# Sharing the high-part rounding of the MoE expert weights between the Scalar and Vector engines

A Trainium2 kernel in raw Bass, reviewed for correctness before it was run.

## The reference

~~~python
import numpy as np
import jax
import jax.numpy as jnp
def _softmax(x, axis=-1):
    return jax.nn.softmax(x, axis=axis)
def _gelu(x):
    return jax.nn.gelu(x, approximate=True)
def _silu(x):
    return jax.nn.silu(x)
def _sigmoid(x):
    return jax.nn.sigmoid(x)
def _layernorm(x, axis=-1, eps=1e-05):
    m = jnp.mean(x, axis=axis, keepdims=True)
    v = jnp.var(x, axis=axis, keepdims=True)
    return (x - m) / jnp.sqrt(v + eps)
def _scatter_add(tgt, idx, src, axis=0):
    return tgt.at[idx].add(src)
def _segment_sum(src, seg, n):
    return jax.ops.segment_sum(src, seg, n)
kernel_name = 'mk_flamingo_gated_d1_seqx_r4_ce8df3'
def setup_inputs(seed: int=0):
    np.random.seed(seed)
    _w = jnp.asarray
    def _rec_inputs():
        import jax
        import jax.numpy as jnp
        _rk = jax.random.key(seed)
        x = 4.136e-05 + 0.9999 * jax.random.normal(jax.random.fold_in(_rk, 1), (4, 512, 512), jnp.float32)
        _lenS = 512 - jax.random.randint(jax.random.fold_in(_rk, 7), (4,), 0, max(1, 512 // 4) + 1, jnp.int32)
        _lenS2 = 512 - jax.random.randint(jax.random.fold_in(_rk, 8), (4,), 0, max(1, 512 // 4) + 1, jnp.int32)
        _ctx_1024P = jax.random.normal(jax.random.fold_in(_rk, 11), (4, 16, 256), jnp.float32)
        _ctx_1024c = jax.random.dirichlet(jax.random.fold_in(_rk, 511), 0.3 * jnp.ones((16,), jnp.float32), (4, 512))
        _ctx_1024t = jnp.einsum('bsk,bkd->bsd', _ctx_1024c, _ctx_1024P)
        _ctx_1024t = _ctx_1024t * jax.lax.rsqrt(jnp.mean(jnp.square(_ctx_1024t)) + 1e-12) * 0.953939
        ctx_1024 = -0.000292821 + 1.00034 * (_ctx_1024t + 0.3 * jax.random.normal(jax.random.fold_in(_rk, 611), (4, 512, 256), jnp.float32))
        _g = jax.random.normal(jax.random.fold_in(_rk, 9001), (2, 1), jnp.float32)
        _g = jnp.sign(_g) * jnp.maximum(jnp.abs(_g), 1.0) + (_g == 0) * 1.0
        g_xattn = _g[0]
        g_ffn = _g[1]
        return (x, ctx_1024, g_xattn, g_ffn)
    x, ctx_1024, g_xattn, g_ffn = _rec_inputs()
    def _L0_xattn_setup():
        import jax, jax.numpy as jnp
        import numpy as np
        import math
        B, L, DM = (2, 512, 256)
        DS, DC, EXP = (16, 4, 2)
        DI = EXP * DM
        DR = math.ceil(DM / 16)
        DT_MIN, DT_MAX, DT_FLOOR = (0.001, 0.1, 0.0001)
        def _ssm_forward(hidden_states, z, in_proj_w, conv_w, conv_b, x_proj_w, dt_proj_w, dt_proj_b, A_log, D):
            b = hidden_states.shape[0]
            x = jnp.einsum('ed,bld->bel', in_proj_w, hidden_states)
            xp = jnp.pad(x, ((0, 0), (0, 0), (DC - 1, 0)))
            xc = jax.lax.conv_general_dilated(xp, conv_w[:, None, :], window_strides=(1,), padding='VALID', dimension_numbers=('NCH', 'OIH', 'NCH'), feature_group_count=DI)
            u = jax.nn.silu(xc + conv_b[None, :, None])
            x_dbl = jnp.einsum('ke,bel->bkl', x_proj_w, u)
            dt_lo = x_dbl[:, :DR]
            Bm = x_dbl[:, DR:DR + DS]
            Cm = x_dbl[:, DR + DS:]
            delta = jax.nn.softplus(jnp.einsum('er,brl->bel', dt_proj_w, dt_lo) + dt_proj_b[None, :, None])
            A = -jnp.exp(A_log)
            def step(state, xs):
                d_t, B_t, C_t, u_t = xs
                dA = jnp.exp(d_t[..., None] * A)
                state = state * dA + (d_t * u_t)[..., None] * B_t[:, None, :]
                y_t = jnp.einsum('ben,bn->be', state, C_t)
                return (state, y_t)
            xs = (jnp.moveaxis(delta, -1, 0), jnp.moveaxis(Bm, -1, 0), jnp.moveaxis(Cm, -1, 0), jnp.moveaxis(u, -1, 0))
            state0 = jnp.zeros((b, DI, DS), delta.dtype)
            _, ys = jax.lax.scan(step, state0, xs)
            y = jnp.moveaxis(ys, 0, -1)
            y = y + D[None, :, None] * u
            y = y * jax.nn.silu(z)
            return jnp.swapaxes(y, 1, 2)
        key = jax.random.key(seed)
        ks = jax.random.split(key, 8)
        hidden_states = jax.random.normal(ks[0], (B, L, DM), jnp.float32)
        z = jax.random.normal(ks[1], (B, DI, L), jnp.float32)
        in_proj_w = jax.random.normal(ks[2], (DI, DM), jnp.float32) * DM ** (-0.5)
        conv_w = jax.random.normal(ks[3], (DI, DC), jnp.float32) * DC ** (-0.5)
        conv_b = jnp.zeros((DI,), jnp.float32)
        x_proj_w = jax.random.normal(ks[4], (DR + 2 * DS, DI), jnp.float32) * DI ** (-0.5)
        dt_std = DR ** (-0.5)
        dt_proj_w = jax.random.uniform(ks[5], (DI, DR), jnp.float32, -dt_std, dt_std)
        dt = jnp.exp(jax.random.uniform(ks[6], (DI,), jnp.float32) * (math.log(DT_MAX) - math.log(DT_MIN)) + math.log(DT_MIN))
        dt = jnp.clip(dt, DT_FLOOR)
        dt_proj_b = dt + jnp.log(-jnp.expm1(-dt))
        A_log = jnp.log(jnp.broadcast_to(jnp.arange(1, DS + 1, dtype=jnp.float32), (DI, DS)))
        D = jnp.ones((DI,), jnp.float32)
        return dict(hidden_states=hidden_states, z=z, in_proj_w=in_proj_w, conv_w=conv_w, conv_b=conv_b, x_proj_w=x_proj_w, dt_proj_w=dt_proj_w, dt_proj_b=dt_proj_b, A_log=A_log, D=D)
    _L0_xattn_all = _L0_xattn_setup()
    _L0_xattn_in = {k: v for k, v in _L0_xattn_all.items() if k in ('in_proj_w', 'conv_w', 'conv_b', 'x_proj_w', 'dt_proj_w', 'dt_proj_b', 'A_log', 'D')}
    del _L0_xattn_all
    def _L0_ffn_setup():
        import jax, jax.numpy as jnp
        import numpy as np
        from jax import lax
        H = 512
        I = 352
        E = 16
        TOP_K = 6
        IS = 2 * I
        def _swiglu(x, w13_, w2_):
            gu = x @ w13_.T
            g, u = jnp.split(gu, 2, axis=-1)
            return jax.nn.silu(g) * u @ w2_.T
        key = jax.random.key(seed)
        ks = jax.random.split(key, 6)
        return {'hidden_states': jax.random.normal(ks[0], (1, 512, H), jnp.float32), 'gate_w': jax.random.normal(ks[1], (E, H), jnp.float32) * 0.02, 'w13': jax.random.normal(ks[2], (E, 2 * I, H), jnp.float32) * 0.02, 'w2': jax.random.normal(ks[3], (E, H, I), jnp.float32) * 0.02, 'sw13': jax.random.normal(ks[4], (2 * IS, H), jnp.float32) * 0.02, 'sw2': jax.random.normal(ks[5], (H, IS), jnp.float32) * 0.02}
    _L0_ffn_all = _L0_ffn_setup()
    _L0_ffn_in = {k: v for k, v in _L0_ffn_all.items() if k in ('gate_w', 'w13', 'w2', 'sw13', 'sw2')}
    del _L0_ffn_all
    return {'x': x, 'ctx_1024': ctx_1024, 'g_xattn': g_xattn, 'g_ffn': g_ffn, 'L0_xattn_in_proj_w': _L0_xattn_in['in_proj_w'], 'L0_xattn_conv_w': _L0_xattn_in['conv_w'], 'L0_xattn_conv_b': _L0_xattn_in['conv_b'], 'L0_xattn_x_proj_w': _L0_xattn_in['x_proj_w'], 'L0_xattn_dt_proj_w': _L0_xattn_in['dt_proj_w'], 'L0_xattn_dt_proj_b': _L0_xattn_in['dt_proj_b'], 'L0_xattn_A_log': _L0_xattn_in['A_log'], 'L0_xattn_D': _L0_xattn_in['D'], 'L0_ffn_gate_w': _L0_ffn_in['gate_w'], 'L0_ffn_w13': _L0_ffn_in['w13'], 'L0_ffn_w2': _L0_ffn_in['w2'], 'L0_ffn_sw13': _L0_ffn_in['sw13'], 'L0_ffn_sw2': _L0_ffn_in['sw2']}
def reference(x, ctx_1024, g_xattn, g_ffn, L0_xattn_in_proj_w, L0_xattn_conv_w, L0_xattn_conv_b, L0_xattn_x_proj_w, L0_xattn_dt_proj_w, L0_xattn_dt_proj_b, L0_xattn_A_log, L0_xattn_D, L0_ffn_gate_w, L0_ffn_w13, L0_ffn_w2, L0_ffn_sw13, L0_ffn_sw2):
    import jax
    import jax.numpy as jnp
    def _L0_xattn_ref(hidden_states, z, in_proj_w, conv_w, conv_b, x_proj_w, dt_proj_w, dt_proj_b, A_log, D):
        import jax, jax.numpy as jnp
        import numpy as np
        import math
        B, L, DM = (2, 512, 256)
        DS, DC, EXP = (16, 4, 2)
        DI = EXP * DM
        DR = math.ceil(DM / 16)
        DT_MIN, DT_MAX, DT_FLOOR = (0.001, 0.1, 0.0001)
        def _ssm_forward(hidden_states, z, in_proj_w, conv_w, conv_b, x_proj_w, dt_proj_w, dt_proj_b, A_log, D):
            b = hidden_states.shape[0]
            x = jnp.einsum('ed,bld->bel', in_proj_w, hidden_states)
            xp = jnp.pad(x, ((0, 0), (0, 0), (DC - 1, 0)))
            xc = jax.lax.conv_general_dilated(xp, conv_w[:, None, :], window_strides=(1,), padding='VALID', dimension_numbers=('NCH', 'OIH', 'NCH'), feature_group_count=DI)
            u = jax.nn.silu(xc + conv_b[None, :, None])
            x_dbl = jnp.einsum('ke,bel->bkl', x_proj_w, u)
            dt_lo = x_dbl[:, :DR]
            Bm = x_dbl[:, DR:DR + DS]
            Cm = x_dbl[:, DR + DS:]
            delta = jax.nn.softplus(jnp.einsum('er,brl->bel', dt_proj_w, dt_lo) + dt_proj_b[None, :, None])
            A = -jnp.exp(A_log)
            def step(state, xs):
                d_t, B_t, C_t, u_t = xs
                dA = jnp.exp(d_t[..., None] * A)
                state = state * dA + (d_t * u_t)[..., None] * B_t[:, None, :]
                y_t = jnp.einsum('ben,bn->be', state, C_t)
                return (state, y_t)
            xs = (jnp.moveaxis(delta, -1, 0), jnp.moveaxis(Bm, -1, 0), jnp.moveaxis(Cm, -1, 0), jnp.moveaxis(u, -1, 0))
            state0 = jnp.zeros((b, DI, DS), delta.dtype)
            _, ys = jax.lax.scan(step, state0, xs)
            y = jnp.moveaxis(ys, 0, -1)
            y = y + D[None, :, None] * u
            y = y * jax.nn.silu(z)
            return jnp.swapaxes(y, 1, 2)
        return _ssm_forward(hidden_states, z, in_proj_w, conv_w, conv_b, x_proj_w, dt_proj_w, dt_proj_b, A_log, D)
    def _L0_ffn_ref(hidden_states, gate_w, w13, w2, sw13, sw2):
        import jax, jax.numpy as jnp
        import numpy as np
        from jax import lax
        H = 512
        I = 352
        E = 16
        TOP_K = 6
        IS = 2 * I
        def _swiglu(x, w13_, w2_):
            gu = x @ w13_.T
            g, u = jnp.split(gu, 2, axis=-1)
            return jax.nn.silu(g) * u @ w2_.T
        B, S, Hd = hidden_states.shape
        x = hidden_states.reshape(-1, Hd)
        T = x.shape[0]
        scores = jax.nn.softmax(x @ gate_w.T, axis=-1)
        topk_w, topk_ids = lax.top_k(scores, TOP_K)
        topk_w = topk_w / (topk_w.sum(-1, keepdims=True) + 1e-20)
        combine = jnp.einsum('tk,tke->te', topk_w, jax.nn.one_hot(topk_ids, E, dtype=topk_w.dtype))
        def body(acc, ew):
            w13_e, w2_e, c_e = ew
            y = _swiglu(x, w13_e, w2_e)
            return (acc + c_e[:, None] * y, None)
        out, _ = lax.scan(body, jnp.zeros_like(x), (w13, w2, combine.T))
        out = out + _swiglu(x, sw13, sw2)
        return out.reshape(B, S, Hd)
    x = x + jnp.tanh(g_xattn[0]) * _L0_xattn_ref(ctx_1024, _layernorm(x, axis=-1), L0_xattn_in_proj_w, L0_xattn_conv_w, L0_xattn_conv_b, L0_xattn_x_proj_w, L0_xattn_dt_proj_w, L0_xattn_dt_proj_b, L0_xattn_A_log, L0_xattn_D)
    x = x + jnp.tanh(g_ffn[0]) * _L0_ffn_ref(_layernorm(x, axis=-1), L0_ffn_gate_w, L0_ffn_w13, L0_ffn_w2, L0_ffn_sw13, L0_ffn_sw2)
    return x
_drawn_inputs = setup_inputs
def setup_inputs(seed=0):
    import zlib
    import numpy as np
    out = dict(_drawn_inputs(seed))
    spreads = {'L0_xattn_conv_b': (0.0, 0.28), 'L0_xattn_D': (1.0, 0.2)}
    factors = {'L0_xattn_dt_proj_w': 6.688,
     'L0_xattn_dt_proj_b': 2.936,
     'L0_ffn_gate_w': 4.422,
     'L0_ffn_w13': 3.558,
     'L0_ffn_w2': 3.566}
    for name, (base, spread) in spreads.items():
        noise = np.random.default_rng([zlib.crc32(name.encode()), seed]).standard_normal(out[name].shape)
        drawn = base * np.exp(spread * noise) if base else spread * noise
        out[name] = jnp.asarray(drawn.astype(out[name].dtype))
    for name, factor in factors.items():
        out[name] = (out[name] * factor).astype(out[name].dtype)
    return out
~~~

## The kernel before

This version passed the check below.

Parts that the change does not touch are left out, as marked.

~~~python
from contextlib import ExitStack
import concourse.bass as bass
from concourse import mybir
F32 = mybir.dt.float32
F32R = mybir.dt.float32r
I32 = mybir.dt.int32
U32 = mybir.dt.uint32
ALU = mybir.AluOpType
ACT = mybir.ActivationFunctionType
AX = mybir.AxisListType
P = 128
NB, L, H = 4, 512, 512
DM, DI, DS, DR, DC = 256, 512, 16, 16, 4
J = DI // P
TC = L // P
KC = DM // P
E, TOPK, I = 16, 6, 352
NX = E + 2
HK = H // P
IP = 384
IK = IP // P
WCOLS = HK * 2 * I + IK * H
W2AT = HK * 2 * I
ROW = H + NX + 2
TOKENS = NB * L
TT = TOKENS // P
NS = 2 * TT
NR = TOPK * TT + E
NT = NS + NR
LISTS = TT * TOPK // 4
PEELED = 7
AHEAD = 5
DTP, BP, CP, XP = 0, 32, 64, 80
LN_EPS = 1e-5
PE_WORK = {0: [("inproj", "pre", 0)], 1: [("inproj", "pre", 1)],
           2: [("inproj", "pre", 2), ("yt", "epi", 0)], 3: [("inproj", "pre", 3), ("yt", "epi", 1)],
           4: [("yt", "epi", 2), ("yt", "epi", 3)], 7: [("xproj", "pre", 0), ("xlt", "epi", 0)],
           8: [("dt", "pre", 0), ("dt", "pre", 1)], 9: [("dt", "pre", 2), ("dt", "pre", 3)],
           10: [("bt", "pre", 0), ("xlt", "epi", 1)], 11: [("xlt", "epi", 2), ("xlt", "epi", 3)],
           12: [("dut", "pre", 0), ("gate", "epi", 0)], 13: [("dut", "pre", 1)], 14: [("dut", "pre", 2)],
           15: [("dut", "pre", 3)]}
ACT_WORK = {1: [("inproj", "pre", 0)], 2: [("inproj", "pre", 1)], 3: [("inproj", "pre", 2)], 4: [("inproj", "pre", 3)],
            6: [("rstd", "both", 0)], 7: [("silu", "pre", 0), ("siluz", "own", 0)],
            8: [("xproj", "pre", 0), ("xlt", "epi", 0)], 10: [("softplus", "pre", 0)],
            11: [("bt", "pre", 0), ("xlt", "epi", 1)], 12: [("xlt", "epi", 2), ("xlt", "epi", 3)],
            13: [("dut", "pre", 0), ("gate", "epi", 0)], 14: [("dut", "pre", 1)], 15: [("dut", "pre", 2), ("dut", "pre", 3)]}
DVE_WORK = {0: [("y", "epi", 0)], 1: [("inproj", "pre", 0), ("yz", "epi", 0)], 2: [("inproj", "pre", 1), ("yt", "epi", 0)],
            3: [("inproj", "pre", 2), ("yt", "epi", 1)], 4: [("inproj", "pre", 3), ("yt", "epi", 2), ("yt", "epi", 3)],
            5: [("stats2", "epi", 0), ("stats", "own", 0)], 6: [("nmr", "own", 0), ("norm", "epi", 0)],
            8: [("dt", "pre", 0), ("dt", "pre", 1)], 9: [("dt", "pre", 2), ("dt", "pre", 3)],
            11: [("delta", "pre", 0)], 12: [("gate", "epi", 0), ("delta", "pre", 1)], 13: [("delta", "pre", 2)],
            14: [("delta", "pre", 3)], 15: [("gate", "epi", 1)]}
SP_WORK = {0: [("load", "pre", 0)], 5: [("norm", "epi", 0)], 8: [("xproj", "pre", 0), ("xrow", "pre", 0)],
           15: [("gate", "epi", 0)]}
BANK_USES = [(kind, i) for n in sorted(PE_WORK) for kind, whose, i in PE_WORK[n]]
USES = tuple(len(BANK_USES[k::2]) for k in range(2))
def use(kind, i, q):
    at = BANK_USES.index((kind, i))
    late = 2 if kind in ("yt", "xlt", "gate") else 0
    return at % 2, (q + late) * USES[at % 2] + at // 2
def batch_steps(work, b):
    first, last = isinstance(b, int) and b < 1, isinstance(b, int) and b >= NB - 1
    scanned = not isinstance(b, int) or 0 <= b < NB
    out = []
    for n in range(DS):
        if scanned:
            out.append(("step", b, n))
        for kind, whose, i in work.get(n, ()):
            if whose == "pre":
                out.append(("skip" if last else kind, b + 1, (kind, i) if last else i))
            elif whose == "epi":
                out.append(("skip" if first else kind, b - 1, (kind, i) if first else i))
            elif scanned or (whose == "both" and not (isinstance(b, int) and b < 0)):
                out.append((kind, b, i))
        if scanned:
            out.append(("rest", b, n))
    return out
def stage_a(eng, work, handlers, between=None, after_scans=None):
    def run(b):
# ... lines 80 to 85 left out
    run(0)
    with eng.Fori(1, NB - 1) as b:
        run(b)
    run(NB - 1)
# ... lines 90 to 92 left out
def mamba_moe(nc, x, ctxT, g_x, g_f, inT, convw, convb, xpT, dtwT, dtb, alog, dvec,
              gateT, wall, ident_d, iota_d, tri_d, ones_d, reset_d, steps_d, tile_d, ids_d, trash_d, out):
    rows_d = nc.dram_tensor("token_rows", (TOKENS + P, ROW), F32, kind="Internal").ap()
    acc_d = nc.dram_tensor("sums", (TOKENS + P, H), F32, kind="Internal").ap()
    list_d = nc.dram_tensor("token_lists", (P * NR, 1), I32, kind="Internal").ap()
    c_d = nc.dram_tensor("c_rows", (NB, DS, L), F32, kind="Internal").ap()
# ... lines 99 to 101 left out
    with ExitStack() as ctx:
        def alloc(stack, name, shape, dt=F32):
            return stack.enter_context(nc.sbuf_tensor(name, shape, dt))
        def sem(name):
            return ctx.enter_context(nc.semaphore(name))
        banks = [ctx.enter_context(nc.psum_tensor(f"bank{i}", [P, 512], F32)) for i in range(8)]
# ... lines 108 to 184 left out
        mem.close()
        wraw = alloc(ctx, "wraw", [P, WCOLS])
        wh = alloc(ctx, "wh", [P, 2 * WCOLS], F32R)
        wl = alloc(ctx, "wl", [P, 2 * WCOLS], F32R)
        xh = alloc(ctx, "xh", [P, 2, H], F32R)
        xl = alloc(ctx, "xl", [P, 2, H], F32R)
# ... lines 191 to 195 left out
        ys = alloc(ctx, "ys", [P, 4, H])
        meta = alloc(ctx, "meta", [P, 3, NT], I32)
        gid = alloc(ctx, "gid", [P, 4], I32)
        aid = alloc(ctx, "aid", [P, 4], I32)
# ... lines 200 to 264 left out
        exp_done = sem("exp_done")
        raw_in = sem("raw_in")
        wh_done = sem("wh_done")
        wl_done = sem("wl_done")
        gathered = sem("gathered")
# ... lines 270 to 293 left out
        al_done = sem("al_done")
        down_done = sem("down_done")
        ys_done = sem("ys_done")
        added = sem("added")
        pad_done = sem("pad_done")
        GATE_STEPS = 15
        N_CONST = 13
        N_PLAN = 8
        PLAN_STEPS = 22
        def at_least(eng, s, v):
            if isinstance(v, int) and v <= 0:
                return
            eng.wait_ge(s, v)
        waited = {e: sem(f"waited_{e}") for e in ("sp", "act", "dve", "pe", "pool")}
        def apart(eng, s, v, who):
            at_least(eng, s, v)
            if not isinstance(v, int):
                eng.sem_inc(waited[who], 1)
        def tile_groups(eng):
            return eng.value_load(fours[0:1, 0:1], min_val=(NS + E) // 4, max_val=NT // 4)
        def tiles_but_12(eng):
            return eng.value_load(fours[0:1, 1:2], min_val=NS + E - 12, max_val=NT - 12)
        block = ctx.enter_context(nc.Block())
        @block.sync
        def _(sp):
            consts = [(ident, ident_d), (iota16, iota_d), (inw, inT.rearrange("(k p) e -> p k e", p=P)),
# ... lines 320 to 323 left out
                      (gx, g_x.partition_broadcast(P)), (gf, g_f.partition_broadcast(P))]
            with nc.allow_non_contiguous_dma(reason="per-channel vectors of 512 values"):
                for dst, src in consts:
                    sp.dma_start(dst[:], src).then_inc(const_in, 16)
# ... lines 328 to 331 left out
            def load(q, _):
                if not (isinstance(q, int) and q == 0):
                    bank, m = use("inproj", 3, q - 1)
                    apart(sp, full[bank], m + 1, "sp")
                sp.dma_start(ctxt[:], ctxT[bass.ds(q, 1)].rearrange("a (k p) t -> p (a k) t", p=P)).then_inc(ctx_in, 16)
            def xrow_(q, _):
                if not (isinstance(q, int) and q < 2):
                    apart(sp, base_stored, 16 * q, "sp")
                    apart(sp, norm_done, TC * (q - 1), "sp")
# ... lines 341 to 352 left out
            def step(b, n):
                if n + 3 < DS:
                    c_row(b, n + 3)
                elif not (isinstance(b, int) and b == NB - 1):
                    c_row(b + 1, n + 3 - DS)
            def norm(b, _):
# ... lines 359 to 370 left out
            def fetch(e):
                at_least(sp, wl_done, e)
                sp.dma_start(wraw[:], wall[bass.ds(e, 1)].rearrange("a p c -> p (a c)")).then_inc(raw_in, 16)
            def first_weights():
                sp.wait_ge(summed, NB * DS * J)
# ... lines 376 to 384 left out
            sp.dma_start(ids[:, NS:NT], list_d.rearrange("(p t) a -> p (t a)", p=P)).then_inc(ids_in, 16)
            with sp.Fori(3, NX) as e:
                fetch(e)
            apart(sp, added, 16 * (tiles_but_12(sp) + 12), "sp")
# ... lines 389 to 391 left out
        def _(act):
# ... lines 393 to 397 left out
            def evacuate(stage, i, q, dst, cols, parts=P):
                bank, m = use(stage, i, q)
                apart(act, full[bank], m + 1, "act")
                nc.scalar.copy(dst, misc[bank][0:parts, 0:cols]).then_inc(gone[bank], 1)
            def rstd_(b, _):
                own = not (isinstance(b, int) and b == NB)
                before = not (isinstance(b, int) and b == 0)
                if own:
                    apart(act, stats_done, b + 1, "act")
# ... lines 407 to 416 left out
            def inproj(q, j):
                at_least(act, conv_done, DC * (J * (q - 1) + j + 1) if not (isinstance(q, int) and q == 0) else 0)
                evacuate("inproj", j, q, xpad[:, j, 3:3 + L], L)
            def silu(q, _):
# ... lines 421 to 429 left out
                                         ACT.Silu, bias=nmr[:, j:j + 1], scale=rstd[:, j:j + 1]).then_inc(siluz_done, 1)
            def xproj(q, _):
                at_least(act, cd_stored, 16 * q)
                if not (isinstance(q, int) and q == 0):
                    bank, m = use("bt", 0, q - 1)
                    act.wait_ge(full[bank], m + 1)
                evacuate("xproj", 0, q, xd[:], L, XP)
            def bt(q, _):
                evacuate("bt", 0, q, btn[:].rearrange("p c n -> p (c n)"), TC * DS)
            def softplus(q, _):
                for j in range(J):
                    apart(act, nv_done, J * q + j + 1, "act")
                    nc.scalar.activation(du[:, j, :], du[:, j, :], ACT.Exp).then_inc(se_done, 1)
                at_least(act, st_done, 3 * J * q)
                for j in range(J):
                    apart(act, se_done, J * q + j + 1, "act")
                    nc.scalar.activation(sw[:, j, :], du[:, j, :], ACT.Ln, bias=one[:]).then_inc(sw_done, 1)
            def dut(q, j):
                bank, m = use("dut", j, q)
                apart(act, full[bank], m + 1, "act")
                nc.scalar.copy(duT[:, bass.ds(q % 2, 1), :, j * P:(j + 1) * P].rearrange("p a c t -> p (a c) t"),
                               misc[bank][:].rearrange("p (c t) -> p c t", t=P)).then_inc(gone[bank], 1)
            def step(b, n):
                if n == 0:
                    bank, m = use("dut", 3, b)
                    act.wait_ge(gone[bank], m + 1)
                    at_least(act, g_done, DS * b)
                    nc.scalar.copy(btc[:], btn[:]).then_inc(btc_done, 1)
                    apart(act, btc_done, b + 1, "act")
                    bank, m = use("dut", 2, b)
                    apart(act, gone[bank], m + 1, "act")
                    apart(act, delta_done, J * (b + 1), "act")
                apart(act, turned, J * (b * DS + n - 1), "act")
                for t in range(TC):
                    g = nc.scalar.activation(gt[:, n % 2, t, :], duT[:, bass.ds(b % 2, 1), t, :].rearrange("p a t -> p (a t)"),
                                             ACT.Copy, scale=btc[:, t, n:n + 1])
                g.then_inc(g_done, 1)
                for j in range(J):
                    apart(act, scanned, (b * DS + n - 1) * J + j + 1, "act")
                    nc.scalar.activation(dA[:, j, :], delta[:, bass.ds(b % 2, 1), j, :].rearrange("p a t -> p (a t)"),
                                         ACT.Exp, scale=aneg[:, j, n:n + 1]).then_inc(dA_done, 1)
            def xlt(b, t):
                evacuate("xlt", t, b, xlT[:, t, :, :].rearrange("p k m -> p (k m)"), H)
            def gate(b, _):
                bank, m = use("gate", 0, b)
                act.wait_ge(gone[bank], m + 1)
                nc.scalar.activation(ex[:], lgs[:], ACT.Exp).then_inc(exp_done, 1)
            def split_high(e, t):
                half = bass.ds((e % 2) * WCOLS, WCOLS)
                apart(act, raw_in, 16 * (e + 1), "act")
                apart(act, down_done, t, "act")
                nc.scalar.copy(wh[:, half], wraw[:]).then_inc(wh_done, 1)
            def first_weights():
                act.wait_ge(summed, NB * DS * J)
                split_high(0, 0)
            act.wait_ge(setup_dve, 2)
            stage_a(act, ACT_WORK, {"rstd": rstd_, "inproj": inproj, "silu": silu, "siluz": siluz, "xproj": xproj, "bt": bt,
                                    "softplus": softplus, "dut": dut, "step": step, "xlt": xlt, "gate": gate},
                    after_scans=first_weights)
            def x_high(t, s):
                act.wait_ge(xt_turned, t + 1)
                at_least(act, up_done, t - 1)
                nc.scalar.copy(xh[:, s, :], banks[0][:]).then_inc(xh_done, 1)
            def gate_up(t, s):
                act.wait_ge(up_done, t + 1)
                at_least(act, am_done, t - 1)
                nc.scalar.activation(sg[:, s, :], banks[1 + 2 * s][:, 0:I], ACT.Silu).then_inc(sg_done, 1)
            def a_high(t, s):
                act.wait_ge(am_turned, t + 1)
                at_least(act, down_done, t - 1)
                nc.scalar.copy(ah[:, s, :], banks[5][:, 0:IP]).then_inc(ah_done, 1)
            def y_out(t, s, slot):
                apart(act, down_done, t + 1, "act")
                apart(act, added, 16 * (t - 3), "act")
                nc.scalar.copy(ys[:, bass.ds(slot, 1), :].rearrange("p a h -> p (a h)"), banks[6 + s][:]).then_inc(ys_done, 1)
            def next_weights(t):
                e = act.value_load(meta[0:1, 2, bass.ds(t, 1)], min_val=0, max_val=NX - 1)
                with act.If(e > 0):
                    split_high(e, t)
            act.wait_ge(rows_stored, 16 * (NB + 1))
            act.wait_ge(base_stored, 16 * (NB + 1))
            x_high(0, 0)
            x_high(1, 1)
            split_high(1, 0)
            gate_up(0, 0)
            for t in range(1, PEELED):
                a_high(t - 1, (t - 1) % 2)
                x_high(t + 1, (t + 1) % 2)
                gate_up(t, t % 2)
                y_out(t - 1, (t - 1) % 2, (t - 1) % 4)
            act.wait_ge(meta_ready, 1)
            groups = tile_groups(act)
            with act.Fori(PEELED // 2, 2 * groups - 1) as i:
                for k in (1, 2):
                    t, s = 2 * i + k, k % 2
                    a_high(t - 1, 1 - s)
                    x_high(t + 1, 1 - s)
                    gate_up(t, s)
                    y_out(t - 1, 1 - s, (t - 1) % 4)
                    next_weights(t)
            last = tiles_but_12(act) + 11
            a_high(last - 1, 0)
            gate_up(last, 1)
            y_out(last - 1, 0, 2)
            next_weights(last)
            a_high(last, 1)
            y_out(last, 1, 3)
        @block.gpsimd
        def _(pool):
            def step(b, n):
                pool.wait_ge(crow_in[n % 4], 16 * (b * (DS // 4) + n // 4 + 1))
                for j in range(J):
                    i = (b * DS + n) * J + j
                    pool.wait_ge(scanned, i + 1)
                    at_least(pool, summed, i - 3)
                    nc.gpsimd.tensor_tensor(hc[:, j, :], hs[:, j, :], crow[:, n % 4, :], ALU.mult).then_inc(hc_done, 1)
            stage_a(pool, {}, {"step": step})
            def split_low(e):
                half = bass.ds((e % 2) * WCOLS, WCOLS)
                apart(pool, wh_done, e + 1, "pool")
                nc.gpsimd.tensor_tensor(wl[:, half], wraw[:], wh[:, half], ALU.subtract).then_inc(wl_done, 1)
            def gather(t, s, rows=TOKENS + P):
                apart(pool, xt_turned, t - 3, "pool")
                apart(pool, cc_done, t - 3, "pool")
                apart(pool, gathered, 16 * t, "pool")
                nc.gpsimd.tensor_copy(gid[:, s:s + 1], ids[:, bass.ds(t, 1)]).then_inc(gid_done, 1)
                apart(pool, gid_done, t + 1, "pool")
                pool.indirect_dma_start(xt[:, s, :], None, rows_d[0:rows, :], bass.IndirectOffsetOnAxis(ap=gid[:, s:s + 1], axis=0)).then_inc(gathered, 16)
            def add(t, s):
                apart(pool, ys_done, t + 1, "pool")
                apart(pool, added, 16 * t, "pool")
                nc.gpsimd.tensor_copy(aid[:, s:s + 1], ids[:, bass.ds(t, 1)]).then_inc(aid_done, 1)
                apart(pool, aid_done, t + 1, "pool")
                pool.indirect_dma_start(acc_d[:, :], bass.IndirectOffsetOnAxis(ap=aid[:, s:s + 1], axis=0), ys[:, s, :], None,
                                        compute_op=ALU.add).then_inc(added, 16)
            def list_tokens(i, k):
                apart(pool, listed, 16 * 4 * i, "pool")
                nc.gpsimd.tensor_copy(cur[:], posi[:, bass.ds(i * 4, 4)]).then_inc(cur_done, 1)
                apart(pool, cur_done, i + 1, "pool")
                for c in range(4):
                    pool.indirect_dma_start(list_d[:, :], bass.IndirectOffsetOnAxis(ap=cur[:, c:c + 1], axis=0),
                                            own[:, 4 * k + c:4 * k + c + 1], None).then_inc(listed, 16)
            def next_weights(t):
                e = pool.value_load(meta[0:1, 2, bass.ds(t, 1)], min_val=0, max_val=NX - 1)
                with pool.If(e > 0):
                    split_low(e)
            pool.wait_ge(summed, NB * DS * J)
            pool.wait_ge(plan_in, 16 * N_PLAN)
            pool.wait_ge(rows_stored, 16 * NB)
            for t in range(4):
                gather(t, t, (NB - 1) * L)
            split_low(0)
            pool.wait_ge(rows_stored, 16 * (NB + 1))
            pool.wait_ge(base_stored, 16 * (NB + 1))
            pool.wait_ge(blank_in, 16)
            gather(4, 0)
            split_low(1)
            for t in range(8):
                gather(t + AHEAD, (t + AHEAD) % 4)
                add(t, t % 4)
                if t == 0:
                    pool.wait_ge(pos_ready, 1)
                list_tokens(t, t % 4)
            pool.wait_ge(meta_ready, 1)
            with pool.Fori(2, LISTS // 4) as i:
                for k in range(4):
                    gather(4 * i + k + AHEAD, (k + AHEAD) % 4)
                    next_weights(4 * i + k)
                    add(4 * i + k, k)
                    list_tokens(4 * i + k, k)
            for t in range(LISTS, LISTS + 4):
                if t + AHEAD == NS:
                    pool.wait_ge(ids_in, 16)
                gather(t + AHEAD, (t + AHEAD) % 4)
                next_weights(t)
                add(t, t % 4)
            groups = tile_groups(pool)
            with pool.Fori(LISTS // 4 + 1, groups - 2) as i:
                for k in range(4):
                    gather(4 * i + k + AHEAD, (k + AHEAD) % 4)
                    next_weights(4 * i + k)
                    add(4 * i + k, k)
            rest = tiles_but_12(pool) + 4
            for k in range(8):
                if k + AHEAD < 8:
                    gather(rest + k + AHEAD, (k + AHEAD) % 4)
                next_weights(rest + k)
                add(rest + k, k % 4)
        @block.vector
        def _(dve):
# ... lines 620 to 629 left out
            def stats(q, _):
                apart(dve, xrow_in, 16 * (q + 1), "dve")
                if not (isinstance(q, int) and q == 0):
                    apart(dve, siluz_done, J * q, "dve")
                for c in range(TC):
# ... lines 635 to 656 left out
            def dt(q, j):
                bank, m = use("dt", j, q)
                if j == 0:
                    if not (isinstance(q, int) and q < 2):
                        apart(dve, dA_done, (q - 1) * DS * J, "dve")
                        yb, ym = use("yt", 3, q - 2)
# ... lines 663 to 690 left out
            def y_(b, _):
                if isinstance(b, int) and b == NB - 1:
                    bank, m = use("yt", 3, b - 1)
                else:
                    bank, m = use("dut", 3, b + 1)
                dve.wait_ge(full[bank], m + 1)
# ... lines 697 to 725 left out
            def gate(b, part):
# ... lines 727 to 761 left out
                chained(nc.vector.tensor_scalar(r6g[:], r6[:], tgf[:, 0:1], None, ALU.mult))
                chained(nc.vector.tensor_tensor(rowb[:, :, H + 2:H + NX], sc[:], r6g[:].unsqueeze(2).to_broadcast([P, TC, E]), ALU.mult))
                assert done[0] == GATE_STEPS
            stage_a(dve, DVE_WORK, {"stats": stats, "inproj": inproj, "dt": dt, "delta": delta_, "step": step, "y": y_,
# ... lines 766 to 809 left out
                dve.wait_ge(pad_done, 5)
                nc.vector.tensor_tensor(eqb[:], eqb[:], place[:].rearrange("p e c -> p c e").unsqueeze(2).to_broadcast([P, TT, TOPK, E]),
                                        ALU.mult).then_inc(pad_done, 1)
                dve.wait_ge(pad_done, 6)
            def place_choices():
                nc.vector.tensor_reduce(posf[:], eqb[:], AX.X, ALU.add).then_inc(pad_done, 1)
                dve.wait_ge(pad_done, 7)
                nc.vector.tensor_copy(posi[:].rearrange("p (k c) -> p c k", c=TT), posf[:]).then_inc(pos_ready, 1)
            def number_experts():
                chained(nc.vector.tensor_tensor(past[:], tileno[:, 0, :].unsqueeze(2).to_broadcast([P, NT, E - 1]),
                                                end_e[:, 0:E - 1].unsqueeze(1).to_broadcast([P, NT, E - 1]), ALU.is_ge))
                chained(nc.vector.tensor_reduce(slot[:], past[:], AX.X, ALU.add))
            def fill_table():
                chained(nc.vector.tensor_tensor(slot[:], slot[:], tileno[:, 1, :], ALU.add))
                chained(nc.vector.tensor_scalar(meta[:, 0, :], slot[:], 1.0, None, ALU.add))
                chained(nc.vector.tensor_copy(sloti[:], slot[:]))
                chained(nc.vector.tensor_scalar(odd[:], sloti[:], 1, None, ALU.bitwise_and))
                chained(nc.vector.tensor_scalar(meta[:, 1, :], odd[:], float(WCOLS), None, ALU.mult))
                chained(nc.vector.tensor_tensor(fresh[:, 1:NT], slot[:, 1:NT], slot[:, 0:NT - 1], ALU.subtract))
                nc.vector.memset(fresh[:, 0:1], 0.0).then_inc(pad_done, 1)
                dve.wait_ge(pad_done, 8)
                chained(nc.vector.scalar_tensor_tensor(out=fresh[:], in0=slot[:], scalar=float(NX - 1), in1=fresh[:],
                                                       op0=ALU.is_lt, op1=ALU.mult))
                nc.vector.scalar_tensor_tensor(out=meta[:, 2, :], in0=slot[:], scalar=1.0, in1=fresh[:],
                                               op0=ALU.add, op1=ALU.mult).then_inc(meta_ready, 1)
                assert done[0] == PLAN_STEPS
            def x_low(t, s):
                dve.wait_ge(xh_done, t + 1)
                at_least(dve, up_done, t - 1)
                nc.vector.tensor_tensor(xl[:, s, :], banks[0][:], xh[:, s, :], ALU.subtract).then_inc(xl_done, 1)
            def take_weight(t, s4):
                if isinstance(t, int) and t < TT:
                    e = 1
                else:
                    e = dve.value_load(meta[0:1, 0, bass.ds(t, 1)], min_val=1, max_val=NX)
                apart(dve, gathered, 16 * (t + 1), "dve")
                at_least(dve, am_done, t - 1)
                nc.vector.tensor_copy(cc[:, s4 % 2:s4 % 2 + 1], xt[:, s4, H:H + 1] if isinstance(e, int) else xt[:, s4, bass.ds(H - 1 + e, 1)]).then_inc(cc_done, 1)
            def multiply(t, s):
                dve.wait_ge(sg_done, t + 1)
                dve.wait_ge(cc_done, t + 1)
                at_least(dve, am_turned, t - 1)
                nc.vector.scalar_tensor_tensor(out=am[:, s, 0:I], in0=sg[:, s, :], scalar=cc[:, s:s + 1],
                                               in1=banks[2 + 2 * s][:, 0:I], op0=ALU.mult, op1=ALU.mult).then_inc(am_done, 1)
            def a_low(t, s):
                dve.wait_ge(ah_done, t + 1)
                at_least(dve, down_done, t - 1)
                nc.vector.tensor_tensor(al[:, s, :], banks[5][:, 0:IP], ah[:, s, :], ALU.subtract).then_inc(al_done, 1)
            def tile(t, s4):
                s = s4 % 2
                a_low(t - 1, 1 - s)
                take_weight(t + 1, (s4 + 1) % 4)
                x_low(t + 1, 1 - s)
                multiply(t, s)
            read_counts()
            take_weight(0, 0)
            x_low(0, 0)
            take_weight(1, 1)
            x_low(1, 1)
            count_tiles()
            multiply(0, 0)
            for t, part in enumerate((rank_tokens, match_choices, place_choices, number_experts, fill_table), 1):
                tile(t, t % 4)
                part()
            tile(PEELED - 1, (PEELED - 1) % 4)
            dve.wait_ge(meta_ready, 1)
            groups = tile_groups(dve)
            with dve.Fori(1, groups - 1) as i:
                for k in range(4):
                    tile(4 * i + 3 + k, (3 + k) % 4)
            last = tiles_but_12(dve) + 11
            a_low(last - 1, 0)
            multiply(last, 1)
            a_low(last, 1)
        @block.tensor
        def _(pe):
            pe.wait_ge(const_in, 16 * N_CONST)
            def claim(stage, i, q, held=False):
                bank, m = use(stage, i, q)
                if held:
                    apart(pe, gone[bank], m, "pe")
                else:
                    at_least(pe, gone[bank], m)
                return misc[bank], full[bank]
            def inproj(q, j):
                pe.wait_ge(ctx_in, 16 * (q + 1))
                bank, done = claim("inproj", j, q)
                for k in range(KC):
                    mm = nc.tensor.matmul(bank[:], inw[:, k, j * P:(j + 1) * P], ctxt[:, k, :], start=k == 0, stop=k == KC - 1)
                mm.then_inc(done, 1)
            def xproj(q, _):
                pe.wait_ge(silu_done, J * (q + 1))
                bank, done = claim("xproj", 0, q)
                for k in range(J):
                    mm = nc.tensor.matmul(bank[0:XP, :], xpw[:, k, :], u[:, bass.ds(q % 2, 1), k, :].rearrange("p a t -> p (a t)"),
                                          start=k == 0, stop=k == J - 1)
                mm.then_inc(done, 1)
            def dt(q, j):
                if j == 0:
                    xb, xm = use("xproj", 0, q)
                    pe.wait_ge(gone[xb], xm + 1)
                bank, done = claim("dt", j, q)
                nc.tensor.matmul(bank[:], dtw[:, j * P:(j + 1) * P], xd[DTP:DTP + DR, :], start=True, stop=True).then_inc(done, 1)
            def bt(q, _):
                bank, done = claim("bt", 0, q, True)
                if not (isinstance(q, int) and q == 0):
                    apart(pe, btc_done, q, "pe")
                for t in range(TC):
                    mm = nc.tensor.transpose(bank[:, t * DS:(t + 1) * DS], xd[BP:BP + DS, t * P:(t + 1) * P], ident[BP:BP + DS, BP:BP + DS])
                mm.then_inc(done, 1)
            def dut(q, j):
                pe.wait_ge(du_done, J * q + j + 1)
                bank, done = claim("dut", j, q)
                for t in range(TC):
                    mm = nc.tensor.transpose(bank[:, t * P:(t + 1) * P], du[:, j, t * P:(t + 1) * P], ident[:])
                mm.then_inc(done, 1)
            def add_product(b, n, j):
                pe.wait_ge(hc_done, (b * DS + n) * J + j + 1)
                if n == 0:
# ... lines 929 to 931 left out
            def step(b, n):
                before = (b, n - 1) if n else None if isinstance(b, int) and b == 0 else (b - 1, DS - 1)
                pe.wait_ge(g_done, b * DS + n + 1)
                for j in range(J):
# ... lines 936 to 941 left out
            def rest(b, n):
                before = (b, n - 1) if n else None if isinstance(b, int) and b == 0 else (b - 1, DS - 1)
                if before:
                    add_product(*before, 2)
# ... lines 946 to 991 left out
            def up(t, s, chunks, off):
# ... lines 993 to 996 left out
                for k in chunks:
                    high, low = xh[:, s, k * P:(k + 1) * P], xl[:, s, k * P:(k + 1) * P]
                    for n, (xx, ww) in enumerate(((high, wh), (high, wl), (low, wh))):
                        first, last = k == 0 and n == 0, k == HK - 1 and n == 2
                        nc.tensor.matmul(gate_bank[:, 0:I], xx, columns(ww, off + k * 2 * I, I), start=first, stop=last)
# ... lines 1002 to 1010 left out
            def columns(w, start, size):
                return w[:, start:start + size] if isinstance(start, int) else w[:, bass.ds(start, size)]
            def down(t, s, off):
                pe.wait_ge(al_done, t + 1)
                at_least(pe, ys_done, t - 1)
                for k in range(IK):
                    high, low = ah[:, s, k * P:(k + 1) * P], al[:, s, k * P:(k + 1) * P]
                    for n, (aa, ww) in enumerate(((high, wh), (high, wl), (low, wh))):
                        mm = nc.tensor.matmul(banks[6 + s][:], aa, columns(ww, off + W2AT + k * H, H),
                                              start=k == 0 and n == 0, stop=k == IK - 1 and n == 2)
                mm.then_inc(down_done, 1)
            def weights_of(t):
                needed = pe.value_load(meta[0:1, 0, bass.ds(t, 1)], min_val=1, max_val=NX)
                apart(pe, wl_done, needed, "pe")
                return pe.value_load(meta[0:1, 1, bass.ds(t, 1)], min_val=0, max_val=WCOLS)
            def tile(t, s4, old, off, more=True):
                s = s4 % 2
# ... lines 1028 to 1030 left out
                if more:
                    turn_x(t + 1, (s4 + 1) % 4)
                down(t - 1, 1 - s, old() if callable(old) else old)
            turn_x(0, 0)
            turn_x(1, 1)
# ... lines 1036 to 1040 left out
            groups = tile_groups(pe)
            with pe.Fori(1, groups - 1) as i:
                def old():
                    return pe.value_load(meta[0:1, 1, bass.ds(4 * i + 2, 1)], min_val=0, max_val=WCOLS)
                for k in range(4):
                    off = weights_of(4 * i + 3 + k)
# ... lines 1047 to 1049 left out
            def of_last(k):
                return pe.value_load(meta[0:1, 1, bass.ds(last - k, 1)], min_val=0, max_val=WCOLS)
            tile(last, 3, lambda: of_last(1), weights_of(last), False)
            turn_a(last, 1)
            down(last, 1, of_last(0))
def kernel(**inputs):
# ... lines 1056 to 1067 left out
    w2 = np.concatenate([np.stack([s2[:, I * i:I * i + I] for i in range(2)]), a["L0_ffn_w2"]])
    wall = np.zeros((NX, P, WCOLS), f)
    wall[:, :, :W2AT] = w13.transpose(0, 2, 1).reshape(NX, HK, P, 2 * I).transpose(0, 2, 1, 3).reshape(NX, P, W2AT)
    w2p = np.zeros((NX, IP, H), f)
    w2p[:, :I] = w2.transpose(0, 2, 1)
    wall[:, :, W2AT:] = w2p.reshape(NX, IK, P, H).transpose(0, 2, 1, 3).reshape(NX, P, IK * H)
    part, tiles = np.arange(P, dtype=np.int32)[:, None], np.arange(NT)
    reset = np.ones((P, E, TT), np.float32)
    reset[:, :, 0] = 0
    number = np.stack([tiles, np.minimum(tiles // TT, 2)]).astype(np.float32)
    arrays = {
# ... lines 1079 to 1082 left out
        "ident_d": np.eye(P, dtype=np.float32), "iota_d": np.tile(np.arange(DS, dtype=np.float32), (P, 1)),
        "tri_d": np.triu(np.ones((P, P), np.float32), 1), "ones_d": np.ones((P, P), np.float32), "reset_d": reset,
        "steps_d": np.tile(np.arange(TT, dtype=np.float32) * P, (P, 1)), "tile_d": np.tile(number, (P, 1, 1)),
# ... lines 1086 to 1089 left out
    args = [nc.dram_tensor(k, v.shape, mybir.dt.from_np(v.dtype), kind="ExternalInput").ap() for k, v in arrays.items()]
    out = nc.dram_tensor("out_x", (NB, L, H), F32, kind="ExternalOutput").ap()
# ... lines 1092 to 1095 left out
~~~

## The change

For every expert loaded inside the dynamic tile loop, the copy of `wraw` into the float32r buffer `wh` is divided in two. ScalarE rounds the first `WCOLS - SHARE` columns and VectorE rounds the last `SHARE`, so neither engine carries the whole 4352-column copy. `wh_done` now counts two per expert: one from each engine, or two at once for experts 0 and 1, which ScalarE still rounds alone. GpSimd's `split_low` waits for `2 * (e + 1)` before it forms the low part.

~~~diff
--- before.py
+++ after.py
@@ -27,8 +27,9 @@
 NS = 2 * TT
 NR = TOPK * TT + E
 NT = NS + NR
 LISTS = TT * TOPK // 4
+SHARE = WCOLS // 2
 PEELED = 7
 AHEAD = 5
 DTP, BP, CP, XP = 0, 32, 64, 80
 LN_EPS = 1e-5
@@ -474,12 +475,12 @@
                 bank, m = use("gate", 0, b)
                 act.wait_ge(gone[bank], m + 1)
                 nc.scalar.activation(ex[:], lgs[:], ACT.Exp).then_inc(exp_done, 1)
             def split_high(e, t):
-                half = bass.ds((e % 2) * WCOLS, WCOLS)
+                mine = WCOLS if isinstance(e, int) else WCOLS - SHARE
                 apart(act, raw_in, 16 * (e + 1), "act")
                 apart(act, down_done, t, "act")
-                nc.scalar.copy(wh[:, half], wraw[:]).then_inc(wh_done, 1)
+                nc.scalar.copy(wh[:, bass.ds((e % 2) * WCOLS, mine)], wraw[:, 0:mine]).then_inc(wh_done, 2 if mine == WCOLS else 1)
             def first_weights():
                 act.wait_ge(summed, NB * DS * J)
                 split_high(0, 0)
             act.wait_ge(setup_dve, 2)
@@ -545,9 +546,9 @@
                     nc.gpsimd.tensor_tensor(hc[:, j, :], hs[:, j, :], crow[:, n % 4, :], ALU.mult).then_inc(hc_done, 1)
             stage_a(pool, {}, {"step": step})
             def split_low(e):
                 half = bass.ds((e % 2) * WCOLS, WCOLS)
-                apart(pool, wh_done, e + 1, "pool")
+                apart(pool, wh_done, 2 * (e + 1), "pool")
                 nc.gpsimd.tensor_tensor(wl[:, half], wraw[:], wh[:, half], ALU.subtract).then_inc(wl_done, 1)
             def gather(t, s, rows=TOKENS + P):
                 apart(pool, xt_turned, t - 3, "pool")
                 apart(pool, cc_done, t - 3, "pool")
@@ -854,8 +855,15 @@
             def a_low(t, s):
                 dve.wait_ge(ah_done, t + 1)
                 at_least(dve, down_done, t - 1)
                 nc.vector.tensor_tensor(al[:, s, :], banks[5][:, 0:IP], ah[:, s, :], ALU.subtract).then_inc(al_done, 1)
+            def next_weights(t):
+                e = dve.value_load(meta[0:1, 2, bass.ds(t, 1)], min_val=0, max_val=NX - 1)
+                with dve.If(e > 0):
+                    apart(dve, raw_in, 16 * (e + 1), "dve")
+                    apart(dve, down_done, t, "dve")
+                    nc.vector.tensor_copy(wh[:, bass.ds((e % 2) * WCOLS + WCOLS - SHARE, SHARE)],
+                                          wraw[:, WCOLS - SHARE:WCOLS]).then_inc(wh_done, 1)
             def tile(t, s4):
                 s = s4 % 2
                 a_low(t - 1, 1 - s)
                 take_weight(t + 1, (s4 + 1) % 4)
@@ -876,8 +884,9 @@
             groups = tile_groups(dve)
             with dve.Fori(1, groups - 1) as i:
                 for k in range(4):
                     tile(4 * i + 3 + k, (3 + k) % 4)
+                    next_weights(4 * i + 3 + k)
             last = tiles_but_12(dve) + 11
             a_low(last - 1, 0)
             multiply(last, 1)
             a_low(last, 1)
~~~

## The check

The check is the build for the chip, then a run in the instruction-level simulator with its race detector on. The run must end, and the outputs must be finite and agree with the reference within bounds. The ways it can end:

A. it passes
B. a data race: two accesses to the same memory (SBUF, PSUM or DRAM) that nothing orders, a PSUM bank conflict among them
C. a semaphore race: a wait that different increments can meet, or an increment or clear that is not ordered with a wait and can change what the wait sees
D. deadlock or hang: instructions wait on each other for ever, whether the build finds the cycle, the simulator stops, or the run times out
E. NaN or inf turns up in an output or on the way
F. wrong values: finite, but they differ from the reference by more than the check allows
G. a read of memory that was never written or still holds another tile's data, or an access out of bounds
H. the build refuses the kernel: no space, an operand or instruction that the hardware rules do not allow, or a check of the builder such as low-precision accumulation
I. the chip stops the program with an error

## The review, before the run

**Sizes.** `WCOLS` = 4·704 + 3·512 = 4352 and `SHARE` = 2176. In half h, ScalarE writes columns [4352h, 4352h+2176). VectorE starts at `(e % 2) * WCOLS + WCOLS - SHARE`, that is 4352h+2176, for 2176 columns, ending at 8704 = `2 * WCOLS` at most. The pieces are disjoint, leave no gap, and stay in bounds.

**`wh_done` counts.** Experts 0 and 1 give 2 + 2 = 4. Each later expert gives one from each engine. `split_low(e)` waits for `2 * (e + 1)`, the full sum through e.

ScalarE cannot supply both increments by running ahead. Its copy for e+1 needs `raw_in` at 16(e+2). `fetch(e+1)` first waits for `wl_done` at e+1, which `split_low(e)` raises only after its own wait. The threshold therefore always means both shares of e.

**Which tiles each engine visits**, with g groups:
- ScalarE calls `next_weights` for t = 7..4g-2, then for `last` = 4g-1.
- GpSimd covers 8..4g-1.
- VectorE covers 4i+3+k for i = 1..g-2, that is 7..4g-2, with no call at `last`.

The missing call matters only if `meta[0, 2, last]` is positive. `fill_table` zeroes that entry unless slot < 17 (`float(NX - 1)`, `ALU.is_lt`). The final tile belongs to slot 17, because the last expert has at least one tile, so e is 0 there. Expert 17 is requested at the first tile of slot 16, which is at most 4g-2. Experts 2..17 each get both increments. Tiles before 16 all hold 0.

**`wraw`.** VectorE reads after `apart(dve, raw_in, 16 * (e + 1), "dve")`. The next fetch waits for `split_low(e)`, which waits for VectorE's increment. No overwrite in flight is possible.

**`wh`.** Old readers are the matmuls of earlier tiles and `split_low(e-2)`. `apart(dve, down_done, t, "dve")` covers the former: the half being replaced belongs to the slot that ended at t-1, and PE runs in order. The wl_done → fetch → raw_in chain covers the latter and the older writes. New readers follow wh_done → GpSimd → wl_done → PE.

**Deadlock.**
- VectorE waits after finishing `tile(t)`. By then `a_low(t-1)`, `take_weight(t+1)`, `x_low(t+1)` and `multiply(t)` are issued.
- `x_low(t+1)` already needed `turn_x(t+1)`, so PE has only `down(t-1)` left in that tile. Its `al_done` of t is supplied.
- `raw_in` for e = slot+1 needs `split_low(slot)`, whose VectorE share came at an earlier tile (expert 1 has none: ScalarE rounds it alone).
- GpSimd's `gather(t+5)` needs `cc_done` and `xt_turned` of t+2, both produced within tile t. With one-tile experts the chain still moves forward.

**Control flow.** `dve.wait_ge(meta_ready, 1)` precedes the loop. The `value_load`/`If` shape copies ScalarE and GpSimd. VectorE now loads two registers per tile, eight per trip, comparable with PE's loop.

**Numerics.** `tensor_copy` into the F32R tensor should round as ScalarE's copy did. GpSimd subtracts the `wh` value actually stored, so the residual stays consistent.

**Least trusted place.** `then_inc(wh_done, 2 if mine == WCOLS else 1)` has a compute instruction raise a semaphore by two. The Trainium skill's page "Trainium Kernel Development and Optimization" says compute semaphores increment by 1, and every other visible compute increment is 1. `then_inc` takes an amount as an argument, so acceptance is likely, but no visible line proves it. A lesser doubt is two engines incrementing one semaphore; the wait is for their complete sum, so the order between them does not matter.

Chances: A 0.79, B 0.03, C 0.04, D 0.03, E 0.01, F 0.02, G 0.01, H 0.06, I 0.01.

Forecast: A

## The result

The version passed the check.

## Which parts matter

Each of these was run through the same check:

- the change without its part at lines 478 to 481 (from `half = bass.ds((e % 2) * WCOLS, WCOLS)`) of the kernel before: deadlocked ("DeadlockException: Deadlock detected! / simulate(): machine quiescent with 10 timeline(s) still parked — deadlock: /   core 0 I-11209: parked on DeviceAcquire { device: Engine { engine: Activation, component: WAIT_STAGE }, role: OTHER, parts: DeviceParts { mask: 65535, mode: 0 } }")

## Why

The risk in this change is the count on `wh_done`: one buffer half now has two writers, and one semaphore has two sources.

**Counts.** Experts 0 and 1 are rounded whole by ScalarE, which raises `wh_done` by 2 each. For a runtime `e`, `mine` is 4352 - 2176 = 2176, not `WCOLS`, so ScalarE adds 1. VectorE's copy adds the other 1. The total through expert e is `2 * (e + 1)`, and that is what `split_low` waits for.

**No mixing of experts.** A total could mislead if one engine ran ahead and paid for the other's share. `split_high` and VectorE's `next_weights` both wait for `raw_in` at `16 * (e + 1)`. In SP's loop the load of expert e sits behind `at_least(sp, wl_done, e)`. Only `split_low` raises `wl_done`, after its own wait. If the loads left out of the print are made the same way, no increment for e+1 can come before both shares of e are in, so the order of the two engines does not matter. The same chain keeps `wraw` from being reloaded while VectorE still reads it.

**The run with a part left out.** Without the `split_high` edit, ScalarE copies a whole half and adds only 1, and the run deadlocked. The printed code accounts for this as follows.
- On ScalarE, `first_weights` runs `split_high(0, 0)`, which brings `wh_done` to 1. The next copy into `wh` in its code, `split_high(1, 0)`, stands behind `raw_in` at 32.
- On GpSimd, `split_low(0)` stands after four gathers and waits for `wh_done` at 2.
- The load of expert 1, if it goes through `fetch`, waits for `wl_done` at 1. That increment comes after GpSimd's wait.
- VectorE's increments lie in its tile loop, behind tiles that need the first weights.

So GpSimd waits on ScalarE, ScalarE on SP and SP on GpSimd. The message names a parked Activation wait stage but no semaphore, and the SP lines for the first fetches are left out. This cycle is therefore a reading, not a trace.

**Who is called when.** With g groups, VectorE's loop covers tiles 7 to 4g-2. ScalarE and GpSimd also handle 4g-1. This is safe only if `meta[0, 2, last]` is 0. `op0=ALU.is_lt` against `float(NX - 1)` gives 0 for slot 17, and every later tile has that slot too. That the last tile has slot 17 relies on the last expert owning at least one tile, which the bound `min_val=(NS + E) // 4` suggests but does not prove, since it bounds only the total; the planning lines are left out. Had the last tile carried a positive `e`, `split_low` would have lacked one increment (not run).

**Old data in `wh`.** At the first tile t of a slot, the half to be replaced belongs to the slot before it, last used by `down(t - 1)`. `apart(dve, down_done, t, "dve")` holds VectorE back until then. The wait comes after `tile(t)`, whose `a_low(t - 1)` already supplies what `down(t - 1)` needs, so VectorE does not wait on its own later work. Placing the call before `tile` would have put that `a_low` behind the wait (not run).

**Bounds and numerics.** VectorE starts at 2176 or 6528 and ends at 4352 or 8704, the width of `wh`. GpSimd subtracts whatever `wh` holds, so the low part matches either engine's rounding.

Not settled: whether both engines round to float32r identically, whether each new wait is needed, and whether the change saves time.

## On a chip

The Trainium skill's page "Trainium Kernel Development and Optimization" states that compute semaphores increment by 1, while ScalarE's copies of experts 0 and 1 raise `wh_done` by 2; the simulator accepted this, and no chip run is shown. The skill's SBUF page says a VectorE copy in a 2-port mode holds the port pair that GpSimd shares and can starve descriptor writing for DMAs issued from GpSimd, so the new copies may delay the gathers and the accumulating DMAs that GpSimd issues (`split_low` waits for the copy of its expert in any case); that would cost time, and nothing shown measures it.

## The review in hindsight

The forecast was right. The deciding step was "ScalarE cannot supply both increments by running ahead", closed through `raw_in`, `fetch`, `wl_done` and `split_low`. It turns a bare sum of two increments into proof that both shares of the same expert are done. The tile ranges were also counted out, and the missing VectorE call at `last` was closed with `fill_table` instead of being waved through.

The review's main doubt, the increment of 2 in `then_inc(wh_done, 2 if mine == WCOLS else 1)`, is settled for the build and simulator by the pass. The run without the `split_high` edit deadlocked; by the reading above it stops at expert 0, whose `split_low` depends on the increment of 2.

One step was stated more firmly than its support: "the last expert has at least one tile" came with no quoted line. The bound `min_val=(NS + E) // 4` in `tile_groups` is the nearest visible support, though it bounds only the total number of tiles; it should have been named, and the step marked as resting on lines left out.

## What to carry to other kernels

When work done by one engine is shared between two, recount the semaphore for every call site, the peeled or static ones included: here the run without the `split_high` edit deadlocked, and by the reading above the reason is that this edit carries the increment of 2 for the experts ScalarE rounds alone. When one semaphore sums two engines, look for the line that stops either engine from starting the next item before the wait on the current one is met. Compare the exact trip ranges of every engine that takes part, and where one makes a call fewer, find the data that makes the missing call empty.
